# A change to a kernel

A Trainium2 kernel in Tile. Each change is traced through the code before it is run; then its result is given, and at the end why.

## The reference

~~~python
import numpy as np
import jax
import jax.numpy as jnp
def _softmax(x, axis=-1):
    return jax.nn.softmax(x, axis=axis)
def _gelu(x):
    return jax.nn.gelu(x, approximate=True)
def _silu(x):
    return jax.nn.silu(x)
def _sigmoid(x):
    return jax.nn.sigmoid(x)
def _layernorm(x, axis=-1, eps=1e-05):
    m = jnp.mean(x, axis=axis, keepdims=True)
    v = jnp.var(x, axis=axis, keepdims=True)
    return (x - m) / jnp.sqrt(v + eps)
def _scatter_add(tgt, idx, src, axis=0):
    return tgt.at[idx].add(src)
def _segment_sum(src, seg, n):
    return jax.ops.segment_sum(src, seg, n)
kernel_name = 'mk_xattn_ffn_d1_seqx_r4_2a1544'
def setup_inputs(seed: int=0):
    np.random.seed(seed)
    _w = jnp.asarray
    def _rec_inputs():
        import jax
        import jax.numpy as jnp
        _rk = jax.random.key(seed)
        x = 7.22e-05 + 1 * jax.random.normal(jax.random.fold_in(_rk, 1), (16, 100, 512), jnp.float32)
        _lenS = 100 - jax.random.randint(jax.random.fold_in(_rk, 7), (16,), 0, max(1, 100 // 4) + 1, jnp.int32)
        _lenS2 = 361 - jax.random.randint(jax.random.fold_in(_rk, 8), (16,), 0, max(1, 361 // 4) + 1, jnp.int32)
        _ctx_2048P = jax.random.normal(jax.random.fold_in(_rk, 11), (16, 16, 512), jnp.float32)
        _ctx_2048c = jax.random.dirichlet(jax.random.fold_in(_rk, 511), 0.3 * jnp.ones((16,), jnp.float32), (16, 361))
        _ctx_2048t = jnp.einsum('bsk,bkd->bsd', _ctx_2048c, _ctx_2048P)
        _ctx_2048t = _ctx_2048t * jax.lax.rsqrt(jnp.mean(jnp.square(_ctx_2048t)) + 1e-12) * 0.953939
        ctx_2048 = -0.000514642 + 1.00011 * (_ctx_2048t + 0.3 * jax.random.normal(jax.random.fold_in(_rk, 611), (16, 361, 512), jnp.float32))
        return (x, ctx_2048)
    x, ctx_2048 = _rec_inputs()
    def _L0_xattn_setup():
        import jax, jax.numpy as jnp
        import numpy as np
        D_MODEL = 512
        NUM_HEADS = 16
        HEAD_DIM = D_MODEL // NUM_HEADS
        def _fq_sym(x, axis):
            s = jnp.max(jnp.abs(x), axis=axis, keepdims=True) / 127.0
            s = jnp.maximum(s, 1e-08)
            q = jnp.clip(jnp.round(x / s), -127.0, 127.0) * s
            return x + jax.lax.stop_gradient(q - x)
        def _fq_unsigned(x, axis):
            s = jnp.max(x, axis=axis, keepdims=True) / 255.0
            s = jnp.maximum(s, 1e-08)
            q = jnp.clip(jnp.round(x / s), 0.0, 255.0) * s
            return x + jax.lax.stop_gradient(q - x)
        key = jax.random.key(seed)
        ks = jax.random.split(key, 8)
        B, N, M, C = (2, 512, 128, D_MODEL)
        return {'x': jax.random.normal(ks[0], (B, N, C), jnp.float32), 'cond': jax.random.normal(ks[1], (B, M, C), jnp.float32), 'Wq': jax.random.normal(ks[2], (C, C), jnp.float32) * 0.02, 'bq': jnp.zeros((C,), jnp.float32), 'Wkv': jax.random.normal(ks[3], (C, 2 * C), jnp.float32) * 0.02, 'bkv': jnp.zeros((2 * C,), jnp.float32), 'Wp': jax.random.normal(ks[4], (C, C), jnp.float32) * 0.02, 'bp': jnp.zeros((C,), jnp.float32)}
    _L0_xattn_all = _L0_xattn_setup()
    _L0_xattn_in = {k: v for k, v in _L0_xattn_all.items() if k in ('Wq', 'bq', 'Wkv', 'bkv', 'Wp', 'bp')}
    del _L0_xattn_all
    def _L0_ffn_setup():
        import jax, jax.numpy as jnp
        import numpy as np
        NORM_EPS = 1e-05
        def _quant_input(x):
            s = 127.0 / jnp.clip(jnp.max(jnp.abs(x), axis=-1, keepdims=True), 1e-05, None)
            return jnp.clip(jnp.round(x * s), -128.0, 127.0) / s
        def _rmsnorm(x, w, eps):
            return x * jax.lax.rsqrt(jnp.mean(x * x, axis=-1, keepdims=True) + eps) * w
        key = jax.random.key(seed)
        k0, k1, k2 = jax.random.split(key, 3)
        dim, hidden = (512, 1408)
        x = jax.random.normal(k0, (4, 512, dim), dtype=jnp.float32)
        w13 = jax.random.normal(k1, (2 * hidden, dim), dtype=jnp.float32) * 0.02
        w2 = jax.random.normal(k2, (dim, hidden), dtype=jnp.float32) * 0.02
        norm_w = jnp.ones((hidden,), dtype=jnp.float32)
        return {'x': x, 'w13': w13, 'w2': w2, 'norm_w': norm_w}
    _L0_ffn_all = _L0_ffn_setup()
    _L0_ffn_in = {k: v for k, v in _L0_ffn_all.items() if k in ('w13', 'w2', 'norm_w')}
    del _L0_ffn_all
    return {'x': x, 'ctx_2048': ctx_2048, 'L0_xattn_Wq': _L0_xattn_in['Wq'], 'L0_xattn_bq': _L0_xattn_in['bq'], 'L0_xattn_Wkv': _L0_xattn_in['Wkv'], 'L0_xattn_bkv': _L0_xattn_in['bkv'], 'L0_xattn_Wp': _L0_xattn_in['Wp'], 'L0_xattn_bp': _L0_xattn_in['bp'], 'L0_ffn_w13': _L0_ffn_in['w13'], 'L0_ffn_w2': _L0_ffn_in['w2'], 'L0_ffn_norm_w': _L0_ffn_in['norm_w']}
def reference(x, ctx_2048, L0_xattn_Wq, L0_xattn_bq, L0_xattn_Wkv, L0_xattn_bkv, L0_xattn_Wp, L0_xattn_bp, L0_ffn_w13, L0_ffn_w2, L0_ffn_norm_w):
    import jax
    import jax.numpy as jnp
    def _L0_xattn_ref(x, cond, Wq, bq, Wkv, bkv, Wp, bp):
        import jax, jax.numpy as jnp
        import numpy as np
        D_MODEL = 512
        NUM_HEADS = 16
        HEAD_DIM = D_MODEL // NUM_HEADS
        def _fq_sym(x, axis):
            s = jnp.max(jnp.abs(x), axis=axis, keepdims=True) / 127.0
            s = jnp.maximum(s, 1e-08)
            q = jnp.clip(jnp.round(x / s), -127.0, 127.0) * s
            return x + jax.lax.stop_gradient(q - x)
        def _fq_unsigned(x, axis):
            s = jnp.max(x, axis=axis, keepdims=True) / 255.0
            s = jnp.maximum(s, 1e-08)
            q = jnp.clip(jnp.round(x / s), 0.0, 255.0) * s
            return x + jax.lax.stop_gradient(q - x)
        B, N, C = x.shape
        H, hd = (NUM_HEADS, HEAD_DIM)
        q = (x @ Wq + bq).reshape(1, B * N, H, hd)
        kv = (cond @ Wkv + bkv).reshape(1, -1, 2, H, hd)
        k, v = (kv[:, :, 0], kv[:, :, 1])
        scale = 1.0 / np.sqrt(hd).astype(np.float32)
        q = jnp.transpose(q * scale, (0, 2, 1, 3))
        k = jnp.transpose(k, (0, 2, 1, 3))
        v = jnp.transpose(v, (0, 2, 1, 3))
        q = _fq_sym(q, axis=-1)
        k = _fq_sym(k, axis=-1)
        v = _fq_sym(v, axis=2)
        attn = jnp.einsum('bhqd,bhkd->bhqk', q, k)
        attn = jax.nn.softmax(attn.astype(jnp.float32), axis=-1)
        attn = _fq_unsigned(attn, axis=-1)
        out = jnp.einsum('bhqk,bhkd->bhqd', attn, v)
        out = jnp.transpose(out, (0, 2, 1, 3)).reshape(B, N, C)
        return out @ Wp + bp
    def _L0_ffn_ref(x, w13, w2, norm_w):
        import jax, jax.numpy as jnp
        import numpy as np
        NORM_EPS = 1e-05
        def _quant_input(x):
            s = 127.0 / jnp.clip(jnp.max(jnp.abs(x), axis=-1, keepdims=True), 1e-05, None)
            return jnp.clip(jnp.round(x * s), -128.0, 127.0) / s
        def _rmsnorm(x, w, eps):
            return x * jax.lax.rsqrt(jnp.mean(x * x, axis=-1, keepdims=True) + eps) * w
        xq = _quant_input(x)
        x13 = jnp.einsum('bsd,fd->bsf', xq, w13)
        x1, x3 = jnp.split(x13, 2, axis=-1)
        gated = jnp.square(jax.nn.relu(x1)) * x3
        inner = _rmsnorm(gated, norm_w, NORM_EPS)
        iq = _quant_input(inner)
        out = jnp.einsum('bsh,dh->bsd', iq, w2)
        return out
    x = x + _L0_xattn_ref(_layernorm(x, axis=-1), ctx_2048, L0_xattn_Wq, L0_xattn_bq, L0_xattn_Wkv, L0_xattn_bkv, L0_xattn_Wp, L0_xattn_bp)
    x = x + _L0_ffn_ref(_layernorm(x, axis=-1), L0_ffn_w13, L0_ffn_w2, L0_ffn_norm_w)
    return x
_drawn_inputs = setup_inputs
def setup_inputs(seed=0):
    import zlib
    import numpy as np
    out = dict(_drawn_inputs(seed))
    spreads = {'L0_xattn_bq': (0.0, 2.0),
     'L0_xattn_bkv': (0.0, 0.1),
     'L0_xattn_bp': (0.0, 0.1),
     'L0_ffn_norm_w': (1.0, 0.2)}
    factors = {'L0_xattn_Wq': 3.69}
    for name, (base, spread) in spreads.items():
        noise = np.random.default_rng([zlib.crc32(name.encode()), seed]).standard_normal(out[name].shape)
        drawn = base * np.exp(spread * noise) if base else spread * noise
        out[name] = jnp.asarray(drawn.astype(out[name].dtype))
    for name, factor in factors.items():
        out[name] = (out[name] * factor).astype(out[name].dtype)
    return out
~~~

## The kernel

This version passes the check below. Parts that the changes do not touch are left out, as marked.

~~~python
import math
from contextlib import ExitStack
import concourse.bass as bass
import concourse.tile as tile
from concourse import mybir
from concourse.masks import make_identity
from concourse._compat import with_exitstack
F32 = mybir.dt.float32
F32R = mybir.dt.float32r
F16 = mybir.dt.float16
BF16 = mybir.dt.bfloat16
I8 = mybir.dt.int8
# ... lines 13 to 16 left out
PSUM = bass.MemoryType.PSUM
DRAM = bass.MemoryType.DRAM
P = 128
C = 512
H = 16
HD = 32
NQ = 1600
NK = 5776
KB = 126
NB = 46
NKP = NB * KB
NT = 13
G = 4
HID = 1408
NF = 11
# ... lines 32 to 37 stand in the diff
    nc = tc.nc
    qscale = 1.0 / math.sqrt(HD)
    dram = ctx.enter_context(tc.tile_pool(name="dram", bufs=1, space=DRAM))
    const = ctx.enter_context(tc.tile_pool(name="const", bufs=1))
    o_dram = dram.tile([NQ, 3 * P], F32, name="o_dram")
    x1_dram = dram.tile([NQ, C], F32, name="x1_dram")
    q_dram = dram.tile([C, NT * P], BF16, name="q_dram")
    ident_f = const.tile([P, P], F32, name="ident_f")
    make_identity(nc, ident_f)
    ident_b = const.tile([P, P], BF16, name="ident_b")
# ... lines 48 to 52 left out
    with tc.tile_pool(name="mask", bufs=1) as mask:
# ... lines 54 to 68 left out
    def bias_parts(f, dst, p0=0):
        m0, m1 = (ident_f[p0 : p0 + 2, p0 + i : p0 + i + 1] for i in (0, 1))
        nc.vector.tensor_copy(dst, f)
        nc.vector.tensor_tensor(f, f, dst.bitcast(F32), ALU.subtract)
        nc.vector.tensor_scalar(f, f, m1, None, ALU.mult)
        nc.vector.scalar_tensor_tensor(dst, dst.bitcast(F32), m0, f, ALU.mult, ALU.add)
    def split(raw, hi, lo, eng):
        nc.scalar.copy(hi, raw)
        eng.tensor_tensor(lo, raw, hi.bitcast(F32), ALU.subtract)
    sv_all = const.tile([P, 4], F32, name="sv_all")
    og = const.tile([P, NT, 2 * HD], F32, name="og")
# ... lines 80 to 82 left out
    genp = gen.enter_context(tc.tile_pool(name="genp", bufs=1, side="right"))
    kb0 = genp.tile([P, NB * P // 2], F32, name="kb0")
    vraw = genp.tile([P, NB + 4, P], F32, name="vraw")
    kints = [b.bitcast(BF16).rearrange("p (t c) -> p t c", c=P) for b in (kb0, kb1)]
    early = ctx.enter_context(tc.tile_pool(name="early", bufs=1))
    window = early.ring(38656)
    v8 = window.tile([P, NB, P], I8, name="v8")
    stack = [window.tile([P, 8, 3 * HD], BF16, name=f"stack{i}") for i in range(2)]
    qTs, kTs = [], []
    for i in range(2):
        qTs.append(window.tile([3 * HD, NQ], BF16, name=f"qT{i}"))
        kTs.append(window.tile([3 * HD, NKP], BF16, name=f"kT{i}"))
    att = ctx.enter_context(ExitStack())
    main = att.enter_context(tc.tile_pool(name="main", bufs=1))
    bkv_r = main.tile([P, 2 * P], F32R, name="bkv_r")
    qs = main.tile([P, NT, H], F32, name="qs")
    nqs = main.tile([P, NT, H], F32, name="nqs")
    qsp = main.tile([P, H // 2], F32, name="qsp")
    nqsp = main.tile([P, H // 2], F32, name="nqsp")
# ... lines 102 to 109 stand in the diff
    qT = {}
    v16 = {}
    cbs = {}
    wts_g = {}
    batch = {}
    fin = {}
    exp_ = {}
    live = False
    def load(g, t):
# ... lines 119 to 121 left out
    def prefetch(g, i):
        if i < 4:
            if i == 0:
                wts_g[g] = genp.tile([P, 4, 2 * P], F32, name=f"wkv_{g}", tag="wkv", bufs=1)
            nc.scalar.dma_start(wts_g[g][:, i, :], wkv[:, g, i, :])
        if i:
            load(g, i - 1)
    def unit_pe(g, t, kb, pool):
        if t == 0 and kb == 0:
            kint[g] = kints[g % 2]
            ks[g] = ring.tile([P, NB, G], F32, name=f"ks_{g}", tag="ks")
        if kb == 0:
            batch["pp", g, t] = pool.tile([P, 2 * P], F32, name=f"pp_{g}_{t}", tag="pp", bufs=1 if live else 4)
        pp = batch["pp", g, t]
        nc.tensor.matmul(pp, cbs[g, t][:, kb, :], wts_g[g][:, kb, :], start=(kb == 0), stop=False)
        if kb == 3:
            nc.tensor.matmul(
                pp,
                (ones_l if t == NB - 1 else ones_m)[32 * g : 32 * g + 2, :],
                bkv_r[32 * g : 32 * g + 2, :],
                start=False,
                stop=True,
            )
    def unit_dve(g, t):
        if t % 2 == 0:
            batch["am", g, t // 2] = ring.tile([P, 2, G], F32, name=f"am_{g}_{t}", tag="am", bufs=3)
        nc.vector.tensor_reduce(
            batch["am", g, t // 2][:, t % 2, :],
            batch["pp", g, t][:, P:].rearrange("p (h d) -> p h d", d=HD),
            AX.X,
            ALU.max,
            apply_absolute_value=True,
        )
    def unit_act(g, t):
        pp = batch.pop(("pp", g, t))
        k = NB + t % 4
        nc.scalar.copy(vraw[:, t : k + 1 : k - t, :], pp.rearrange("p (two c) -> p two c", two=2))
        if g:
            load(g, t + 3)
    def keys_scale(g, u):
        (nc.gpsimd if live else nc.vector).tensor_scalar(
            ks[g][:, 2 * u : 2 * u + 2, :], batch.pop(("am", g, u)), 1.0 / 127.0, 1e-8, ALU.mult, ALU.max
        )
    def keys_inverse(g, u):
        batch["rs", g, u] = ring.tile([P, 2, G], F32, name=f"rs_{g}_{u}", tag="rs", bufs=3)
        nc.vector.reciprocal(batch["rs", g, u], ks[g][:, 2 * u : 2 * u + 2, :])
    def keys_round(g, u):
        k = NB + (2 * u) % 4
        kv = vraw[:, k : k + 2, :].rearrange("p t (h d) -> p (t h) d", d=HD)
        nc.gpsimd.tensor_tensor(
            kv,
            kv,
            batch.pop(("rs", g, u)).rearrange("p t h -> p (t h)").unsqueeze(2).broadcast_to([P, 2 * G, HD]),
            ALU.mult,
        )
        mb = magic.unsqueeze(1).broadcast_to([P, 2, P])
        nc.gpsimd.tensor_tensor(vraw[:, k : k + 2, :], vraw[:, k : k + 2, :], mb, ALU.add)
        nc.gpsimd.tensor_tensor(kint[g][:, 2 * u : 2 * u + 2, :], vraw[:, k : k + 2, :], mb, ALU.subtract)
    def values_max(g, t0):
        t1 = min(t0 + 4, NB)
        if t0 == 0:
            fin["vm"] = genp.tile([P, P], F32, name=f"vm_{g}", tag="vm", bufs=1)
        vm = fin["vm"] if t0 == 0 else genp.tile([P, P], F32, name=f"vp_{g}_{t0}", tag="vp", bufs=1)
        nc.vector.tensor_reduce(
            vm, vraw[:, t0:t1, :].rearrange("p t c -> p c t"), AX.X, ALU.max, apply_absolute_value=True
        )
        if t0:
            nc.vector.tensor_tensor(fin["vm"], fin["vm"], vm, ALU.max)
    def values_turn(g, pool):
        fin["pt"] = pool.tile([P, P], F32, name=f"vmt_{g}", tag="tr")
        nc.tensor.transpose(fin["pt"], fin["vm"], ident_f)
    def values_scale(g):
        vmx = genp.tile([P, 1], F32, name=f"vmx_{g}", tag="vmx", bufs=1)
        nc.vector.reduce_max(vmx, fin["pt"], axis=AX.X)
        nc.vector.tensor_scalar(sv_all[:, g : g + 1], vmx, 1.0 / 127.0, 1e-8, ALU.mult, ALU.max)
        fin["rsv"] = genp.tile([P, 1], F32, name=f"rsv_{g}", tag="rsv", bufs=1)
        nc.vector.reciprocal(fin["rsv"], sv_all[:, g : g + 1])
    def values_diag(g):
        fin["diag"] = genp.tile([P, P], F32, name=f"diag_{g}", tag="vm", bufs=1)
        nc.gpsimd.tensor_scalar(fin["diag"], ident_f, fin["rsv"], None, ALU.mult)
    def values_spread(g, pool):
        fin["pb"] = pool.tile([P, P], F32, name=f"rsvb_{g}", tag="tr")
        nc.tensor.matmul(fin["pb"], ones_f, fin["diag"], start=True, stop=True)
    def values_keep(g):
        fin["rsvb"] = genp.tile([P, P], F32, name=f"rsvs_{g}", tag="vp", bufs=1)
        nc.scalar.copy(fin["rsvb"], fin["pb"])
    def values_round(g, t0, t1):
        nc.vector.tensor_tensor(
            v8[:, t0:t1, :],
            vraw[:, t0:t1, :],
            fin["rsvb"].unsqueeze(1).broadcast_to([P, t1 - t0, P]),
            ALU.mult,
        )
    def next_stack():
        exp_["n"] = exp_.get("n", 0) + 1
        return stack[exp_["n"] % 2]
    def keys_split(h, c0, parts=(0, 1, 2)):
        g, hh = divmod(h, G)
        n = min(8, NB - c0)
        if 0 in parts:
            if c0 == 0:
                kT[h] = kTs[h % 2]
            exp_["st", h, c0] = next_stack()
            exp_["kd", h, c0] = ring.tile([P, 8, HD], F32, name=f"kd_{h}_{c0}", tag="kd", bufs=1)
            ki = kint[g][:, c0 : c0 + n, hh * HD : (hh + 1) * HD]
            sc_ = ks[g][:, c0 : c0 + n, hh : hh + 1].broadcast_to([P, n, HD])
        kd = exp_["kd", h, c0][:, :n, :]
        st = [exp_["st", h, c0][:, :n, i * HD : (i + 1) * HD] for i in range(3)]
        if 0 in parts:
            nc.gpsimd.tensor_tensor(kd, ki, sc_, ALU.mult)
            nc.gpsimd.tensor_tensor(st[0], ki, sc_, ALU.mult)
        if 1 in parts:
            nc.gpsimd.tensor_tensor(st[1], kd, st[0], ALU.subtract)
            nc.gpsimd.tensor_tensor(kd, kd, st[0], ALU.subtract)
        if 2 in parts:
            nc.gpsimd.tensor_tensor(st[2], kd, st[1], ALU.subtract)
    def keys_turn(h, c0, pool):
        n = min(8, NB - c0)
        st = exp_.pop(("st", h, c0))
        pt = exp_["pt", h, c0] = pool.tile([3 * HD, 8, P], BF16, name=f"kt_{h}_{c0}", tag="tr")
        for b in range(n):
            nc.tensor.transpose(pt[:, b, :], st[:, b, :], ident_b)
    def keys_keep(h, c0):
        n = min(8, NB - c0)
        nc.scalar.copy(
            kT[h][:, c0 * KB : (c0 + n) * KB].rearrange("p (b k) -> p b k", k=KB), exp_.pop(("pt", h, c0))[:, :n, 2:]
        )
    def query_load(h, c0=0, c1=NQ):
        qT[h] = qTs[h % 2]
        for r in range(3):
            nc.scalar.dma_start(qT[h][r * HD : (r + 1) * HD, c0:c1], q_dram[h * HD : (h + 1) * HD, c0:c1])
    def values_copy(h, i):
        hh = h % G
        if i == 0:
            v16[h] = ring.tile([P, NB, HD], F16, name=f"v16_{h}", tag="v16")
        b0, b1 = (0, NB // 2) if i == 0 else (NB // 2, NB)
        nc.gpsimd.tensor_copy(v16[h][:, b0:b1, :], v8[:, b0:b1, hh * HD : (hh + 1) * HD])
# ... lines 259 to 262 left out
    def values_sum_keep(h):
        ps = exp_.pop(("vs", h))
        exp_["s32", h] = ring.tile([NB, HD], F32, name=f"s32_{h}", tag="s32", bufs=1)
        exp_["row0", h] = ring.tile([NB, HD], F16, name=f"row0_{h}", tag="row0", bufs=1)
        nc.scalar.copy(exp_["s32", h], ps)
        nc.scalar.copy(exp_["row0", h], exp_["s32", h])
        nc.scalar.dma_start(v16[h][0:1, :, :], exp_["row0", h])
    def values_rest(h):
        r = exp_["row1", h] = ring.tile([NB, HD], F16, name=f"row1_{h}", tag="row1", bufs=1)
        nc.gpsimd.tensor_tensor(r, exp_.pop(("s32", h)), exp_.pop(("row0", h)), ALU.subtract)
    def values_rest_keep(h):
        nc.scalar.dma_start(v16[h][1:2, :, :], exp_.pop(("row1", h)))
    CH = (480, 480, 448)
# ... lines 276 to 288 left out
    def piece_load(k, eng=nc.scalar):
        if k < 24:
            c, i, kb = order[k]
            c0 = i * HID + sum(CH[:c])
            eng.dma_start(staging(k, CH[c]), w13[:, kb, c0 : c0 + CH[c]])
        else:
            eng.dma_start(staging(k, C), w2[:, k - 24, :])
    def piece_high(k):
        c, i, kb = order[k] if k < 24 else (3, 0, k - 24)
        nc.scalar.copy(last_w[c][0][:, i * 4 + kb, :], staging(k, (*CH, C)[c]))
    def piece_low(k, eng=nc.gpsimd):
        c, i, kb = order[k] if k < 24 else (3, 0, k - 24)
        hi, lo = (m[:, i * 4 + kb, :] for m in last_w[c])
        eng.tensor_tensor(lo, staging(k, (*CH, C)[c]), hi.bitcast(F32), ALU.subtract)
# ... lines 303 to 309 stand in the diff
        tc.manual_schedule(),
    ):
        wkh = pro.tile([P, 4, 2 * P], F32R, name="wkh", bufs=1)
        wkl = pro.tile([P, 4, 2 * P], F32R, name="wkl", bufs=1)
        wqh = pro.tile([P, 4, C], F32R, name="wqh", bufs=1)
        wql = pro.tile([P, 4, C], F32R, name="wql", bufs=1)
        bkv_f = pro.tile([P, 2 * P], F32, name="bkv_f", bufs=1)
        bq_r = pro.tile([2, C], F32R, name="bq_r", bufs=1)
# ... lines 318 to 334 stand in the diff
            for kb in range(4):
                for a, b in ((hi, wkh), (hi, wkl), (lo, wkh)):
                    nc.tensor.matmul(pp, a[:, kb, :], b[:, kb, :], start=(kb == 0 and b is wkh and a is hi), stop=False)
            nc.tensor.matmul(pp, (ones_l if t == NB - 1 else ones_m)[0:2, :], bkv_r[0:2, :], start=False, stop=True)
        def norm_load(t):
            xn = pairs["xn", t] = pro.tile([P, C], F32, name=f"xn_{t}", tag="xn", bufs=3)
            if t < NT - 1:
                nc.scalar.dma_start(xn, xin[t * P : (t + 1) * P, :])
            else:
                nc.scalar.dma_start(xn[0:64, :], xin[t * P : NQ, :])
                nc.scalar.dma_start(xn[64:P, :], xin[t * P : NQ, :])
        def norm_stats(t):
            st = pro.tile([P, 6], F32, name=f"st_{t}", tag="st")
            mv = pairs["mv", t] = pro.tile([P, 2], F32, name=f"mv_{t}", tag="mv")
            nc.vector.bn_stats(st, pairs["xn", t])
            nc.vector.bn_aggr(mv, st)
        def norm_root(t):
            sd = pairs["sd", t] = pro.tile([P, 1], F32, name=f"sd_{t}", tag="sd")
            nc.scalar.activation(sd, pairs["mv", t][:, 1:2], AF.Sqrt, bias=eps_t)
        def norm_apply(t):
            mv, sd = pairs.pop(("mv", t)), pairs.pop(("sd", t))
            nc.vector.reciprocal(sd, sd)
            xn = pairs["xn", t]
            nc.vector.tensor_scalar(xn, xn, mv[:, 0:1], sd, ALU.subtract, ALU.mult)
        def query_transpose(t):
            pt = pps.tile([P, 4, P], F32, name=f"xnt_{t}", tag="xnt")
# ... lines 361 to 368 stand in the diff
            xh, xl = pairs.pop(("xh", t)), pairs.pop(("xl", t))
            pq = pairs["pq", t] = pps.tile([P, C], F32, name=f"pq_{t}", tag="pq", bufs=2)
            for kb in range(4):
                for a, b in ((xh, wqh), (xh, wql), (xl, wqh)):
                    nc.tensor.matmul(pq, a[:, kb, :], b[:, kb, :], start=(kb == 0 and b is wqh and a is xh), stop=False)
            nc.tensor.matmul(pq, ones_r, bq_r, start=False, stop=True)
        def query_codes(t):
            pq = pairs.pop(("pq", t)).rearrange("p (h d) -> p h d", d=HD)
            am = pro.tile([P, H], F32, name=f"qam_{t}", tag="qam")
            nc.vector.tensor_reduce(am, pq, AX.X, ALU.max, apply_absolute_value=True)
            nc.vector.tensor_scalar(qs[:, t, :], am, qscale / 127.0, 1e-8, ALU.mult, ALU.max)
            nc.vector.tensor_scalar(nqs[:, t, :], qs[:, t, :], -1.0, None, ALU.mult)
            rq = pro.tile([P, H], F32, name=f"rq_{t}", tag="rq", bufs=1)
            nc.vector.reciprocal(rq, qs[:, t, :])
            nc.vector.tensor_scalar(rq, rq, qscale, None, ALU.mult)
            qi = pairs["qi", t] = pro.tile([P, C], I8, name=f"qi_{t}", tag="qi", bufs=1)
            nc.vector.tensor_tensor(
                qi.rearrange("p (h d) -> p h d", d=HD), pq, rq.unsqueeze(2).broadcast_to([P, H, HD]), ALU.mult
            )
        def query_store(t):
            q16 = pro.tile([P, C], BF16, name=f"q16_{t}", tag="q16", bufs=1)
            nc.scalar.copy(q16, pairs.pop(("qi", t)))
            q16T = pro.tile([P, 4, P], BF16, name=f"q16T_{t}", tag="q16T")
            nc.sync.dma_start_transpose(q16T, q16)
            nc.sync.dma_start(q_dram[:, t * P : (t + 1) * P].rearrange("(g c) t -> c g t", c=P), q16T)
        def unit(g, t):
            for kb in range(4):
                unit_pe(g, t, kb, pps)
            unit_dve(g, t)
            unit_act(g, t)
            if t % 2:
# ... lines 400 to 488 stand in the diff
    for s in score:
        nc.gpsimd.memset(s[:, NK:], -1e30)
    small = att.enter_context(tc.tile_pool(name="small", bufs=4))
    psa = ctx.enter_context(tc.tile_pool(name="psa", bufs=1, space=PSUM, reuse_waits="tile"))
    scores_ps = att.enter_context(ExitStack())
    sps = scores_ps.enter_context(tc.tile_pool(name="sps", bufs=1, space=PSUM, reuse_waits="tile"))
    with tc.manual_schedule():
        tiles = []
        for hp in range(H // 2):
            tiles += [(2 * hp, t) for t in range(NT)]
            tiles += [(2 * hp + 1, t) for t in range(NT - 1)]
        NTI = len(tiles)
        plan = [{"pool": [], "turn": [], "pe": [], "dve": [], "act0": [], "act": []} for _ in range(NTI + 8)]
        def put(n, where, fn, *args, first=False):
            plan[n][where].insert(0 if first else len(plan[n][where]), lambda: fn(*args))
        def plan_keys(h, n, c0):
            put(n, "pool", keys_split, h, c0)
            put(n + 1, "turn", keys_turn, h, c0, psa)
            put(n + 1, "act0", keys_keep, h, c0)
        def plan_values(h, n0, n1):
            put(n0, "pool", values_copy, h, 0)
            put(n1, "pool", values_copy, h, 1)
            put(n1 + 1, "turn", values_sum, h, psa)
            put(n1 + 1, "act0", values_sum_keep, h)
            put(n1 + 2, "pool", values_rest, h)
            put(n1 + 2, "act", values_rest_keep, h)
        def plan_unit(g, t, n):
            for kb in range(4):
                put(n, "pe", unit_pe, g, t, kb, psa)
            put(n, "dve", unit_dve, g, t)
            put(n, "act", unit_act, g, t)
            if t % 2:
                put(n + 1, "pool", keys_scale, g, t // 2)
                put(n + 1, "dve", keys_inverse, g, t // 2)
                put(n + (3 if 12 < n % 50 < 35 else 2), "pool", keys_round, g, t // 2)
        def open_last():
            gen.close()
            pool = ctx.enter_context(tc.tile_pool(name="last", bufs=1, side="right", reuse_waits="tile"))
            last["bp"] = pool.tile([1, C], F32, name="bp_s")
            nc.scalar.dma_start(last["bp"], bp)
            last["wp"] = pool.tile([P, 4, C], F32, name="wp_s")
# ... lines 530 to 542 left out
        def part_turn(j):
            r = height[j]
            pt = last["pt"] = psa.tile([P, 4, P], F32, name=f"pot_{j}", tag="pp")
# ... lines 546 to 563 left out
        def keep_busy(first, tag="pp"):
# ... lines 565 to 596 left out
        def a_turn(t):
            r = height[t]
            pt = turn_ps(f"ott_{t}", F32, [P, P])
# ... lines 600 to 647 left out
        def b_up(t, c):
            r = height[t]
            w = CH[c]
            c0 = sum(CH[:c])
# ... lines 652 to 669 left out
        def b_gate(t, c):
            r = height[t]
            w = CH[c]
            c0 = sum(CH[:c])
# ... lines 674 to 680 left out
        def b_codes(t):
# ... lines 682 to 685 left out
            nc.scalar.activation(s1, s1, AF.Sqrt, bias=eps_t[:r], scale=1.0 / HID)
            nc.vector.tensor_scalar(top, tiny(t, r, 13), tiny(t, r, 14), tiny(t, r, 15), ALU.max, ALU.max)
            nc.vector.reciprocal(rr, s1)
            nc.vector.tensor_scalar(inv2, top, rr, 1e-5, ALU.mult, ALU.max)
            nc.vector.tensor_scalar(inv2, inv2, 1.0 / 127.0, None, ALU.mult)
            nc.vector.reciprocal(s1, inv2)
            nc.vector.tensor_tensor(s1, s1, rr, ALU.mult)
            for f0, f1 in ((0, 768), (768, HID)):
                nc.vector.tensor_scalar(g[:r, f0:f1], g[:r, f0:f1], s1, MAGIC, ALU.mult, ALU.add)
                nc.vector.tensor_scalar(gq[:r, f0:f1], g[:r, f0:f1], MAGIC, None, ALU.subtract)
        def b_turn(t):
            r = height[t]
            gq, gT = T["gq"], T["gT"]
            for f0 in range(0, NF, 4):
# ... lines 700 to 703 left out
                nc.scalar.copy(gT[:, f0 : f0 + n, :r], pg[:, :n, :r])
        def b_down(t):
            r = height[t]
            gT = T["gT"]
            py = T["py", t] = psa.tile([P, C], F32, name=f"py_{t}", tag="oacc")
# ... lines 709 to 713 left out
        def b_out(t):
            r = height[t]
            py, x1 = T.pop(("py", t)), T.pop(("x1", t))
            nc.vector.scalar_tensor_tensor(x1[:r], py[:r], tiny(t, r, 19), x1[:r], ALU.mult, ALU.add)
            nc.sync.dma_start(out[t * P : t * P + r, :], x1[:r])
        for g in range(H // G):
            base = g * 50
            h = g * G
            for i in range(6):
                for hx, start in ((h + 1, 0), (h + 2, 13), (h + 3, 25), (h + 4, 38)):
                    if hx < H:
                        plan_keys(hx, base + start + 2 * i, 8 * i)
            if g == 0:
                put(1, "turn", values_sum, h, psa)
                put(1, "act0", values_sum_keep, h)
                put(2, "pool", values_rest, h, first=True)
                put(2, "act0", values_rest_keep, h)
            for hx, n0, n1 in ((h + 1, 5, 7), (h + 2, 18, 20), (h + 3, 30, 32), (h + 4, 43, 47)):
                if hx < H:
                    plan_values(hx, base + n0, base + n1)
                    put(base + n0, "act", query_load, hx)
            if g + 1 == H // G:
                for kb in range(4):
                    put(base + 1, "act", weight_load, kb)
                    put(base + 3, "pool", weight_scale, kb)
                for j in range(NT):
                    n = base + 6 + 3 * j
                    put(n - 1, "act", part_load, j, True)
                    put(n + 1, "turn", part_turn, j)
                    put(n + 1, "act0", part_keep, j)
# ... lines 744 to 747 left out
                    if len(plan[n + 1]["turn"]) == 1:
# ... lines 749 to 767 left out
                put(base + 48, "turn", a_turn, 0)
                put(base + 49, "pe", a_project, 0)
                put(base + 49, "turn", a_turn, 1)
                break
            for t in range(EARLY, NB):
                plan_unit(g + 1, t, base + t - EARLY)
            x = base + NB - EARLY - 1
            for i in range(12):
                put(base + max(i, min(45, 4 * i + 3) - EARLY + 1), "dve", values_max, g + 1, 4 * i)
            put(x + 2, "turn", values_turn, g + 1, psa)
            put(x + 2, "dve", values_scale, g + 1)
            put(x + 3, "pool", values_diag, g + 1, first=True)
            put(x + 3, "turn", values_spread, g + 1, psa)
            put(x + 3, "act0", values_keep, g + 1)
            for i in range(9):
                put(x + 3 + i, "dve", values_round, g + 1, NB * i // 9, NB * (i + 1) // 9)
            if g + 2 < H // G:
                for i in range(4):
                    put(x + 1 + i, "act", prefetch, g + 2, i)
                for t in range(EARLY):
                    plan_unit(g + 2, t, x + 5 + t)
        rTs = {}
        oacc = {}
        WINDOWS = (
            ((0, 0, 0), (1, 1, 8), (0, 1, 8), (0, 1, 16), (0, 1, 14)),
            ((0, 0, 0), (1, 0, 8), (0, 2, 8), (0, 1, 16), (0, 1, 14)),
        )
        def av(n, a, b):
            h, t = tiles[n]
            if t < NT - 1:
                if t == 0 and a == 0:
                    oacc[h] = psa.tile([P, NT, HD], F32, name=f"oacc_{h}", tag="oacc")
# ... lines 800 to 817 left out
            if b == NB and (t == NT - 1 or (t == NT - 2 and h % 2 == 1)):
# ... lines 819 to 821 left out
        def evacuate(h, n, t0):
            i = h % 2
            to = og if h < H - 2 else last["og"]
            n1 = n % 50 + 1
            t1 = tiles[n][1] + 1
# ... lines 827 to 841 left out
        def store(h, og):
            c0 = h * HD
# ... lines 844 to 850 left out
        def exponentials(which, i):
# ... lines 852 to 854 left out
            nc.scalar.activation(
# ... lines 856 to 859 left out
                scale=s1,
# ... lines 861 to 868 left out
        for n in range(NTI):
# ... lines 870 to 880 left out
            for c in range(5):
# ... lines 882 to 907 left out
                turn, units, blocks = WINDOWS[n % 2][c]
# ... lines 909 to 945 left out
        def parts(k0, k1):
# ... lines 947 to 954 left out
        tail_ps.append(ctx.enter_context(tc.tile_pool(name="tps", bufs=1, space=PSUM, reuse_waits="tile")))
# ... lines 956 to 1087 left out
def kernel(**inputs):
# ... lines 1089 to 1091 left out
    arrays, args = {}, []
    for i, a in enumerate(_layout(inputs)):
        arrays[f"in_{i}"] = a
        args.append(nc.dram_tensor(f"in_{i}", a.shape, mybir.dt.from_np(a.dtype), kind="ExternalInput").ap())
    args.append(nc.dram_tensor("out_0", (NQ, C), F32, kind="ExternalOutput").ap())
# ... lines 1097 to 1100 left out
~~~

## The check

Each version is built for the chip and then run in the instruction-level simulator with its race detector on. The run must end, and the outputs must be finite and agree with the reference within bounds. A version can fail by a data race, a semaphore race, a deadlock, NaN or inf, wrong values, a read of memory that it has not written, or a refusal by the build. The simulator fills memory that was never written with NaN and refuses most reads of bytes that still belong to an earlier tile. Tile gives a tile its slot at its first write; tiles of one tag take their slots in the order in which the code first writes them, while other ready work may be reordered; a deadlock over slots is found when the kernel is built. The race detector takes semaphore waits and drains, with what follows from them, as order. Queue order serves between TensorE's matmuls and transposes, except in the row-tile case below; on another engine it does not order a compute instruction's write after an earlier compute instruction's read, whatever the distance. It also counts as data races, when nothing orders them, two engines on one PSUM bank and 32-partition quadrant, reads included; two matmuls from different row tiles of one tiling mode into one bank and quadrant; and two Pool instructions in which different Q7 cores both read or both write the same 16 partitions, the cores being counted from each operand's start partition. A wait on an engine's compute instruction covers its earlier compute instructions. Most reads of SBUF or PSUM bytes last written under another tensor's name are refused, padding included.

## Change 1, to the kernel above

~~~diff
--- before.py
+++ after.py
@@ -32,6 +32,13 @@
 LN255 = math.log(255.0)
 MAGIC = 12582912.0
 LAG = 3
+EARLY = 10
+WHEN = {
+    "context": -5.3, "high": -2.3, "low": -2.0, "max": 0.9, "keep": 1.3, "scale": 1.0, "inverse": 1.35,
+    "round": 1.5, "values": 1.35, "split": 1.9, "turn": 7.8, "first": 9.3, "every": 3.2, "load": -7.1,
+    "stats": -5.0, "root": -3.6, "apply": -1.9, "move": 0.15, "project": 1.6, "codes": 2.5, "store": 4.0,
+    "early": 1.0, "finish": 1.6,
+}
 CHUNKS = ((1536, 1024, 1536, 1024, 656), (1024, 1536, 1024, 1536, 656))
 @with_exitstack
 def xattn_ffn(ctx: ExitStack, tc: tile.TileContext, xin, ctxt, wq, bq, wkv, bkv, wp, bp, w13, w2, nw, out):
@@ -102,8 +109,6 @@
     usum = main.tile([P, 2, 50], F32, name="usum")
     ring = att.enter_context(tc.tile_pool(name="ring", bufs=2))
     codes = [main.tile([P, NB, P], F16, name=f"codes{i}") for i in range(2)]
-    for s in codes:
-        nc.gpsimd.memset(s, 1024.0)
     kint = {}
     ks = {}
     kT = {}
@@ -303,7 +308,6 @@
     height = [P if t < NT - 1 else NQ - (NT - 1) * P for t in range(NT)]
     last = {}
     last_w = {}
-    EARLY = 10
     with (
         tc.tile_pool(name="pro", bufs=2) as pro,
         tc.tile_pool(name="pps", bufs=1, space=PSUM) as pps,
@@ -318,17 +322,19 @@
         parts = {}
         pairs = {}
         def staged(name, src, rows=P):
-            raw = parts[name] = pro.tile([P, C], F32, name=name, tag="raw", bufs=5)
+            raw = parts[name] = pro.tile([P, C], F32, name=name, tag="raw", bufs=6)
             nc.sync.dma_start(raw[0:rows], src)
         def context(t):
             if t < NB:
                 staged(f"cr_{t}", ctxt[:, t].rearrange("p k c -> p (k c)"))
-        def halve(t):
-            if t < NB:
-                raw = parts.pop(f"cr_{t}").rearrange("p (k c) -> p k c", c=P)
-                hi = parts["h", t] = pro.tile([P, 4, P], F32R, name=f"ch_{t}", tag="ch", bufs=4)
-                lo = parts["l", t] = pro.tile([P, 4, P], F32R, name=f"cl_{t}", tag="cl", bufs=4)
-                split(raw, hi, lo, nc.vector if t % 3 else nc.gpsimd)
+        def context_high(t):
+            raw = parts[f"cr_{t}"].rearrange("p (k c) -> p k c", c=P)
+            parts["h", t] = pro.tile([P, 4, P], F32R, name=f"ch_{t}", tag="ch", bufs=3)
+            nc.scalar.copy(parts["h", t], raw)
+        def context_low(t):
+            raw = parts.pop(f"cr_{t}").rearrange("p (k c) -> p k c", c=P)
+            lo = parts["l", t] = pro.tile([P, 4, P], F32R, name=f"cl_{t}", tag="cl", bufs=3)
+            (nc.vector if t % 3 else nc.gpsimd).tensor_tensor(lo, raw, parts["h", t].bitcast(F32), ALU.subtract)
         def first_unit(t):
             hi, lo = parts.pop(("h", t)), parts.pop(("l", t))
             pp = batch["pp", 0, t] = pps.tile([P, 2 * P], F32, name=f"pp_0_{t}", tag="pp", bufs=4)
@@ -361,8 +367,11 @@
             xn = pairs.pop(("xn", t))
             for kb in range(4):
                 nc.tensor.transpose(pt[:, kb, :], xn[:, kb * P : (kb + 1) * P], ident_f)
+            pairs["xT", t] = pt
+        def query_move(t):
+            pt = pairs.pop(("xT", t))
             xh = pairs["xh", t] = pro.tile([P, 4, P], F32R, name=f"xh_{t}", tag="xh")
-            xl = pairs["xl", t] = pro.tile([P, 4, P], F32R, name=f"xl_{t}", tag="xl", bufs=1)
+            xl = pairs["xl", t] = pro.tile([P, 4, P], F32R, name=f"xl_{t}", tag="xl")
             nc.scalar.copy(xh, pt)
             nc.vector.tensor_tensor(xl, pt, xh.bitcast(F32), ALU.subtract)
         def query_project(t):
@@ -400,89 +409,90 @@
                 keys_scale(g, t // 2)
                 keys_inverse(g, t // 2)
                 keys_round(g, t // 2)
+        jobs = []
+        def at(when, fn, *args):
+            jobs.append((when, len(jobs), fn, args))
         for i in (0, 1):
             staged(f"wk_{i}", wkv[:, 0, 2 * i : 2 * i + 2, :].rearrange("p k c -> p (k c)"))
-        for t in range(3):
-            context(t)
         for g in range(4):
             nc.scalar.dma_start(
                 bkv_f[32 * g : 32 * g + 2, :], bkv[:, g * 2 * P : (g + 1) * 2 * P].broadcast_to([2, 2 * P])
             )
-        for i in (0, 1):
-            raw = parts.pop(f"wk_{i}").rearrange("p (k c) -> p k c", k=2)
-            split(raw, wkh[:, 2 * i : 2 * i + 2, :], wkl[:, 2 * i : 2 * i + 2, :], nc.vector)
-        context(3)
-        for t in range(3):
-            halve(t)
-        bias_parts(bkv_f[0:2, :], bkv_r[0:2, :])
         kint[0] = kints[0]
         ks[0] = ring.tile([P, NB, G], F32, name="ks_0", tag="ks")
-        def every3(t, first, f):
-            if t >= first and (t - first) % 3 == 0 and (t - first) // 3 < NT:
-                f((t - first) // 3)
-        for t in range(NB + 6):
-            context(t + 4)
-            if t in (1, 2, 3, 4):
-                staged(f"wq_{t - 1}", wq[:, t - 1, :])
-            if t == 5:
-                staged("bq", bq.broadcast_to([2, C]), 2)
-            halve(t + 3)
-            if t < NB:
-                first_unit(t)
-            every3(t, 10, query_transpose)
-            every3(t, 12, query_project)
-            if t < NB:
-                unit_dve(0, t)
-                unit_act(0, t)
-                if t % 2:
-                    keys_scale(0, t // 2)
-                    keys_inverse(0, t // 2)
-            if t % 2 == 0 and 1 < t <= NB:
-                keys_round(0, t // 2 - 1)
-            for c0 in range(0, NB, 8):
-                t1 = min(c0 + 8, NB)
-                if t1 <= t < t1 + 3:
-                    keys_split(0, c0, (t - t1,))
-                if t == t1 + 4:
-                    keys_turn(0, c0, pps)
-                    keys_keep(0, c0)
-            if t % 4 == 0 and 0 < t < NB or t == NB:
-                values_max(0, (t - 1) // 4 * 4)
-            if t == NB:
-                values_turn(0, pps)
-                values_scale(0)
-                values_diag(0)
-            if t == NB + 1:
-                values_spread(0, pps)
-                values_keep(0)
-            if NB + 2 <= t < NB + 6:
-                i = t - NB - 2
-                values_round(0, NB * i // 4, NB * (i + 1) // 4)
-            every3(t, 1, norm_load)
-            every3(t, 5, norm_stats)
-            every3(t, 6, norm_root)
-            every3(t, 8, norm_apply)
-            every3(t, 12, query_codes)
-            every3(t, 13, query_store)
-            if 1 <= t < 4:
-                bias_parts(bkv_f[32 * t : 32 * t + 2, :], bkv_r[32 * t : 32 * t + 2, :], 32 * t)
-            if t in (2, 3, 4, 5):
-                split(parts.pop(f"wq_{t - 2}"), wqh[:, t - 2, :], wql[:, t - 2, :], nc.gpsimd)
-            if t == 7:
-                bias_parts(parts.pop("bq")[0:2], bq_r)
-            if t == 40:
-                query_load(0, 0, 8 * P)
-            if NB <= t < NB + 4:
-                prefetch(1, t - NB)
-        query_load(0, 8 * P, NQ)
+        def halve_weights(name, hi, lo, eng):
+            raw = parts.pop(name)
+            split(raw.rearrange("p (k c) -> p k c", c=hi.shape[-1]) if len(hi.shape) > 2 else raw, hi, lo, eng)
+        for i in (0, 1):
+            k = slice(2 * i, 2 * i + 2)
+            at(-2.5, halve_weights, f"wk_{i}", wkh[:, k, :], wkl[:, k, :], nc.vector)
+        for g in range(4):
+            k = slice(32 * g, 32 * g + 2)
+            at(-0.5 if g == 0 else 4 + g, bias_parts, bkv_f[k, :], bkv_r[k, :], 32 * g)
+        for i in range(4):
+            at(i + 0.5, staged, f"wq_{i}", wq[:, i, :])
+            at(i + 2.5, halve_weights, f"wq_{i}", wqh[:, i, :], wql[:, i, :], nc.gpsimd)
+        at(5.5, staged, "bq", bq.broadcast_to([2, C]), 2)
+        at(8.0, lambda: bias_parts(parts.pop("bq")[0:2], bq_r))
+        for t in range(NB):
+            at(max(t + WHEN["context"], -3.0), context, t)
+            at(max(t + WHEN["high"], -2.0), context_high, t)
+            at(max(t + WHEN["low"], -2.0), context_low, t)
+            at(t, first_unit, t)
+            at(t + WHEN["max"], unit_dve, 0, t)
+            at(t + WHEN["keep"], unit_act, 0, t)
+            if t % 2:
+                u = t // 2
+                at(t + WHEN["scale"], keys_scale, 0, u)
+                at(t + WHEN["inverse"], keys_inverse, 0, u)
+                at(t + WHEN["round"], keys_round, 0, u)
+            if t % 4 == 3 or t == NB - 1:
+                at(t + WHEN["values"], values_max, 0, t // 4 * 4)
+            if t % 8 == 7 or t == NB - 1:
+                c0 = t // 8 * 8
+                for i in range(3):
+                    at(t + WHEN["split"] + i, keys_split, 0, c0, (i,))
+                at(t + WHEN["turn"], keys_turn, 0, c0, pps)
+                at(t + WHEN["turn"], keys_keep, 0, c0)
+        for t in range(NT):
+            n = WHEN["first"] + WHEN["every"] * t
+            for name, fn in (
+                ("load", norm_load),
+                ("stats", norm_stats),
+                ("root", norm_root),
+                ("apply", norm_apply),
+                ("move", query_move),
+                ("project", query_project),
+                ("codes", query_codes),
+                ("store", query_store),
+            ):
+                at(max(n + WHEN[name], -2.0), fn, t)
+            at(n, query_transpose, t)
+        n = WHEN["first"] + WHEN["every"] * 7 + WHEN["store"] + 4
+        at(n, query_load, 0, 0, 8 * P)
+        at(NB + 2, query_load, 0, 8 * P, NQ)
+        for i in range(2):
+            at(20 + 10 * i, nc.gpsimd.memset, codes[i], 1024.0)
+        n = NB + WHEN["finish"] - 1
+        at(n + 0.1, values_turn, 0, pps)
+        at(n + 0.1, values_scale, 0)
+        at(n + 0.2, values_diag, 0)
+        at(n + 0.7, values_spread, 0, pps)
+        at(n + 0.7, values_keep, 0)
+        for i in range(4):
+            at(n + 1 + 0.2 * i, values_round, 0, NB * i // 4, NB * (i + 1) // 4)
+        at(n + 1.5, values_copy, 0, 0)
+        at(n + 2, values_copy, 0, 1)
+        for i in range(4):
+            at(NB - 5 + i, prefetch, 1, i)
+        for t in range(EARLY):
+            at(NB - 1 + WHEN["early"] + t, unit, 1, t)
+        for job in sorted(jobs, key=lambda job: job[:2]):
+            job[2](*job[3])
         pair = qs[:, NT - 1, :].rearrange("p (a two) -> p a two", two=2)
         nc.vector.tensor_copy(qsp[0:64, :], pair[0:64, :, 0])
         nc.vector.tensor_copy(qsp[64:P, :], pair[64:P, :, 1])
         nc.vector.tensor_scalar(nqsp, qsp, -1.0, None, ALU.mult)
-        values_copy(0, 0)
-        values_copy(0, 1)
-        for t in range(EARLY):
-            unit(1, t)
     live = True
     late = att.enter_context(tc.tile_pool(name="late", bufs=1, reuse_waits="tile"))
     score = [late.tile([P, NKP], F32, name=f"score{i}") for i in range(2)]
~~~

### Trace

**Step 1. Hunks in order.**
- Hunk 1: adds `EARLY = 10` and the `WHEN` offsets at module level.
- Hunk 2: takes out the early memset of `codes`.
- Hunk 3: drops the local `EARLY`.
- Hunk 4: tag "raw" goes from 5 to 6 buffers; `halve` becomes `context_high` and `context_low`; tags "ch" and "cl" go from 4 to 3.
- Hunk 5: splits `query_transpose` into it and `query_move`; tag "xl" goes from 1 buffer to the pool's 2.
- Hunk 6: replaces the prologue loop by `jobs`, sorted by (time, index). Group 0's units, keys and values, the queries, the memsets, `prefetch(1, i)` and `unit(1, t)` now share one order. Touched: `vraw`, `v8`, `kint`, `ks`, tags "pp", "tr", "wkv", "vm", "vp".

**Step 2. Do the six "raw" slots suffice?** `wk_0` and `wk_1` are staged first, contexts 0, 1 and 2 at -3.0, context 3 at -2.3: six live, after which the weights leave at -2.5, in fact before context 3. A context lives from t-5.3 to t-2.0, so at most four are live. `wq_i` lives from i+0.5 to i+2.5, so at most two. At 2.5 `halve_weights` of `wq_0` has a lower index than the staging of `wq_2`, so it runs first. At 5.5 the same holds for `wq_3` against `bq`. The peak is six, which fits.

**Step 3. "ch", "cl" and "xn" with three buffers.** `context_high(3)` is at 0.7, after `first_unit(0)` at 0: tiles 1, 2 and 3 are live. `context_low(2)` is at 0.0, as is `first_unit(0)`, which was appended earlier and so goes first. For xn, a load is at n-7.1 and its transpose at n; with a period of 3.2, three are live (offsets 0, 3.2, 6.4 of 7.1). Each fits.

**Step 4. Are weights and biases ready before use?** `bias_parts` for rows 0:2 is at -0.5, before `first_unit(0)`. `wq` halves finish at 5.5 and `bq_r` at 8.0; the first `query_project` is at 9.3 + 1.6 = 10.9. For `wk`, `hi.shape[-1]` is 256, so raw becomes [P, 2, 256], matching `wkh[:, k, :]`. The lambda pops `parts` before the later `def parts` rebinds that name. These are in order. The codes memsets at 20 and 30 come in the prologue, ahead of the main part.

**Step 5. The query chain.** "xnt" has one buffer: written at n, read at n+0.15, written again at n+3.2. "qi" is written at n+2.5, read at n+4.0, written next at n+5.7. "pq" has two buffers and spans 0.9. No slot problem arises.

**Step 6. Does group 1 overwrite group 0's raw values in `vraw`?** `unit_act` writes
`nc.scalar.copy(vraw[:, t : k + 1 : k - t, :], ...)` with `k = NB + t % 4`: value half to slot t, key half to slot 46 + t%4. The jobs `at(NB - 1 + WHEN["early"] + t, unit, 1, t)` are at 46, 47, 48 and so on. Value rounding has n = 46 + 1.6 - 1 = 46.6, so `values_round(0, ...)` is at 47.6, 47.8, 48.0 and 48.2.
- At 46.0, `unit(1, 0)` writes slot 0 with group 1 values.
- At 47.0, `unit(1, 1)` writes slot 1.
- At 47.6, `values_round(0, 0, 11)` reads slots 0 to 10, of which 0 and 1 are already group 1's.

The dependency that Tile builds follows traced order, so the read waits for the new writes. Group 0's `v8` for key blocks 0 and 1 is therefore group 1's values under group 0's scale. `unit(1, 2)` at 48.0 follows the first rounding, so the values damage is two blocks of 46.

**Step 7. The key slots at the same seam.** `unit_act(0, 44)` at 45.3 writes keys to slot 46 + 0 = 46. `keys_round(0, 22)` is at 45 + 1.5 = 46.5 and handles `vraw[:, 46:48, :]`, since (44) % 4 is 0. Between them:
- 46.0: `unit(1, 0)` writes its keys to slot 46.
- 46.3: `unit_act(0, 45)` writes slot 47.
- 46.5: `keys_round(0, 22)` multiplies slots 46 and 47 by group 0's inverses, adds `magic` in place, and writes `kint[0]` blocks 44 and 45. Block 44 is now made from group 1's keys.

The in-place add leaves slot 46 holding a rounded code plus the magic constant (the printed `MAGIC` is 12582912; the filling of `magic` itself is left out).
- 47.0: `unit(1, 1)` writes slot 47 and, t being odd, calls `keys_round(1, 0)` over slots 46 and 47.

Slot 46 should hold raw keys of group 1, block 0, but holds about 1.26e7. It is multiplied by a reciprocal scale (about 127 over a key maximum), giving around 1e9, so `kint[1]` block 0 is enormous. In heads 4 to 7 those 126 keys yield scores millions in size, which swamp the softmax. That is a gross error.

A middle trip for contrast: `keys_round(0, 10)` at 21 + 1.5 = 22.5 reads slots 46 and 47; the next writer of slot 46 is `unit_act(0, 24)` at 25.3. The four-slot rotation holds inside group 0 and breaks only where t restarts: NB is 46, 46 % 4 = 2, so blocks 44 and 45 use slots 0 and 1 of the rotation, the same as group 1's blocks 0 and 1.

**Step 8. Could this appear as a race or an unwritten read?** All accesses go to one tile, `vraw`, and Tile sets semaphores for each pair in traced order. The bytes were written under that name. So the order is well defined and simply wrong.

**Step 9. Remaining seams.** `values_max(0, 44)` at 46.35 reads slots 44 and 45, the latter written at 46.3; group 1 has not touched them. `prefetch(1, i)` at 41 to 44 allocates "wkv" first at i = 0 and loads blocks 0 to 2 before `unit(1, 0)`; the body of `load` is left out. `batch["am", ...]` has three buffers: am of (0, 22) leaves at 46.0 by `keys_scale`, whose index precedes `unit(1, 0)`. "pp" holds at most two or three of four. Nothing there fails earlier.

**Step 10. Weighing.** Steps 6 and 7 hold on every schedule, because they follow the traced order. NaN is a lesser possibility: the huge scores could strain the exponentials' bias in fp32, but the maximum is subtracted and the printed lines show no certain overflow. The forecast is that the build and the run end, and outputs are finite but far from the reference, through overwritten `vraw` slots 0, 1 and 46.

Verdict before the run: it gives wrong values (chance of passing: 4 in 100).

### Result

The version produced NaN or inf.

~~~text
NonfiniteError: q_dram_62 has 6144 nan elements, 33.33333333333333%
~~~

## Trying a fix

The message reports 6144 NaN elements, one third of 18432. That count is the load `q_dram[0:32, 1024:1600]`, 32 rows by 576 columns; the bad third is 32 by 192, columns 1408 to 1599: query tiles 11 and 12. `query_store` runs at 9.3 + 3.2t + 4.0, so at 48.5 and 51.7, while the added `at(NB + 2, query_load, 0, 8 * P, NQ)` runs at 48 and reads unwritten DRAM. The load must follow tile 12's store; five more periods after the first load's 39.7 give 55.7. The same slip of order, found in steps 6 and 7, stands at `unit(1, t)`: it starts at 46, before `keys_round(0, 22)` at 46.5 and `values_round` from 47.6. `"early": 3.0` starts it at 48, after the reads of slots 46, 47 and 0.

~~~diff
--- before.py
+++ after.py
@@ -38,5 +38,5 @@
     "round": 1.5, "values": 1.35, "split": 1.9, "turn": 7.8, "first": 9.3, "every": 3.2, "load": -7.1,
     "stats": -5.0, "root": -3.6, "apply": -1.9, "move": 0.15, "project": 1.6, "codes": 2.5, "store": 4.0,
-    "early": 1.0, "finish": 1.6,
+    "early": 3.0, "finish": 1.6,
 }
 CHUNKS = ((1536, 1024, 1536, 1024, 656), (1024, 1536, 1024, 1536, 656))
@@ -471,5 +471,5 @@
         n = WHEN["first"] + WHEN["every"] * 7 + WHEN["store"] + 4
         at(n, query_load, 0, 0, 8 * P)
-        at(NB + 2, query_load, 0, 8 * P, NQ)
+        at(n + WHEN["every"] * (NT - 8), query_load, 0, 8 * P, NQ)
         for i in range(2):
             at(20 + 10 * i, nc.gpsimd.memset, codes[i], 1024.0)
~~~

All stores of q_dram now precede the load that reads them. Group 1 writes `vraw` slot 0 at 48.0, after its reader at 47.6, and slot 1 at 49.0; the key slots are free from 46.5. No tile or buffer is added, and the "am", "pp" and "wkv" lifetimes stay ordered. The remaining risk is a fault in the left-out lines, or another reordered access that the NaN stopped the run from reaching. A pass is likely. Chance of passing: 85 in 100.

The patched version passed the check.

The run confirms that the two moves together pass; the patched version was not run on a chip. The later query load cures the fault that the message reports, and every job of the change stays. Moving "early" answers steps 6 and 7, but no run tested that hunk alone, so its need rests on the printed order of the jobs and not on a run. It places group 1's units two job times later against group 0's finish.

## Why change 1 failed

Jobs are traced in sorted order, and Tile takes its dependencies from that order: a read traced first is not held for a later store; the store is held for the read. The old kernel was safe because its second `query_load` stood after the loop, whose last store was at t = 49 of 52 trips.

A chip would be harmed (not run): by the code's order, the last queries of head 0 would come from whatever DRAM held.

The trace in hindsight. No step visited `query_load`. Step 5 followed the query chain to `query_store` and checked only slots ("qi", "pq", "xnt"). Setting the load beside the last store would have shown the inversion. Step 8 asked about unwritten reads for `vraw` alone, and step 9's list of remaining seams left this load out. Step 10's forecast of finite outputs was therefore wrong.

Steps 6 and 7 hold as arithmetic, but the run stopped on the NaN and never reported that second fault. The patched version moves those units as well, so its pass does not show what they alone would have done.

Step 2 counts six "raw" tiles at the start and then contradicts itself; five are live there, since the weights leave at -2.5, before context 3. Six is reached only later, with four contexts and two `wq` pieces.

To carry over. When a loop is rewritten as jobs sorted by time, compare each read's time with the last write that it needs, in DRAM and on the chip alike, and with the next write that replaces those bytes. Tile takes dependencies from the traced order: it does not delay a read for a write traced after it, and it does not bring a read ahead of a write traced before it.
